# A change to a kernel

A Trainium2 kernel in Tile for eight cores. Each change is traced through the code before it is run; then its result is given, and at the end why.

## The kernel

This version passes the check below.

~~~python
from concourse import bass, mybir
from concourse.masks import make_identity
F32 = mybir.dt.float32
BF16 = mybir.dt.bfloat16
F16 = mybir.dt.float16
ALU = mybir.AluOpType
AF = mybir.ActivationFunctionType
P = 128
D = 1024
KT = 8
E = 8
R = 16
EPS = 1e-5
OFF = 1024.0
def input_shard_spec():
    return {
        "x": ("core_a", ("core_b", "hbm"), None),
        "ctx_4096": ("core_a", None, None),
    }
def kernel(tc, ins, outs):
    nc = tc.nc
    out = outs[0][:, :, :].flatten_outer_dims()
    x = ins["x"][:, :, :].flatten_outer_dims()
    ctx = ins["ctx_4096"][:, :, :].flatten_outer_dims()
    W, Bv = ins["L0_ffn_base_w"][:, :], ins["L0_ffn_base_b"]
    A = ins["L0_ffn_lora_A"][:, :, :].flatten_outer_dims()
    LB, G = ins["L0_ffn_lora_B"], ins["L0_ffn_gate_w"]
    sc = [ins[f"L0_xattn_{n}"] for n in ("x1_scale", "x1_zp", "x2_scale", "x2_zp")]
    with (
        tc.sbuf_pool(name="const", bufs=1) as cp,
        tc.sbuf_pool(name="work", bufs=1) as wp,
        tc.sbuf_pool(name="rot", bufs=3) as rp,
        tc.psum_pool(name="pst", bufs=3) as pst,
        tc.psum_pool(name="psm", bufs=1) as psm,
    ):
        scal = cp.tile([P, 4], BF16, name="scal")
        for i in range(4):
            nc.gpsimd.dma_start(scal[:, i : i + 1], sc[i][:].rearrange("(a b) -> a b", b=1).broadcast_to([P, 1]))
        xt = wp.tile([P, D], BF16, name="xt")
        nc.sync.dma_start(xt[:], x)
        ctxt = [wp.tile([P, D], BF16, name=f"ctx{k}") for k in range(KT)]
        wt = [wp.tile([P, D], BF16, name=f"w{k}") for k in range(KT)]
        for k in range(KT):
            (nc.sync if k % 2 else nc.scalar).dma_start(ctxt[k][:], ctx[k * P : (k + 1) * P, :])
        at = wp.tile([P, D], BF16, name="at")
        nc.sync.dma_start(at[:], A)
        gt = wp.tile([E, D], BF16, name="gt")
        nc.sync.dma_start(gt[:], G[:, :])
        bvt = wp.tile([1, D], BF16, name="bvt")
        nc.sync.dma_start(bvt[:], Bv[:].rearrange("(a b) -> a b", a=1))
        lbt = wp.tile([P, E, 8, R], BF16, name="lbt")
        nc.sync.dma_start(lbt[:], LB[:, :, :].rearrange("e (p j) r -> p e j r", j=8))
        for k in range(KT):
            (nc.sync if k % 2 else nc.scalar).dma_start(wt[k][:], W[k * P : (k + 1) * P, :])
        idh = cp.tile([P, P], F16, name="idh")
        make_identity(nc, idh[:])
        idb = cp.tile([P, P], BF16, name="idb")
        nc.vector.tensor_copy(idb[:], idh[:])
        onesc = cp.tile([P, 1], F16, name="onesc")
        nc.vector.memset(onesc[:], 1.0)
        onesr = cp.tile([1, P], BF16, name="onesr")
        nc.vector.memset(onesr[:], 1.0)
        epst = cp.tile([P, 1], F32, name="epst")
        nc.vector.memset(epst[:], EPS)
        sf = cp.tile([P, 4], F32, name="sf")
        nc.vector.tensor_copy(sf[:], scal[:])
        rs = cp.tile([P, 4], F32, name="rs")
        nc.vector.reciprocal(rs[:], sf[:])
        zo = cp.tile([P, 4], F32, name="zo")
        nc.vector.tensor_scalar(zo[:], sf[:], OFF, None, op0=ALU.add)
        cs = cp.tile([P, 1], F32, name="cs")
        nc.vector.tensor_mul(cs[:], sf[:, 0:1], sf[:, 2:3])
        rs1, z1o, rs2, z2o = rs[:, 0:1], zo[:, 1:2], rs[:, 2:3], zo[:, 3:4]
        def ln_scale(src, nm):
            st = cp.tile([P, 2, 6], F32, name=f"st{nm}")
            for h in range(2):
                nc.vector.bn_stats(st[:, h, :], src[:, h * 512 : (h + 1) * 512])
            mv = cp.tile([P, 2], F32, name=f"mv{nm}")
            nc.vector.bn_aggr(mv[:], st[:])
            sd = cp.tile([P, 1], F32, name=f"sd{nm}")
            nc.scalar.activation(sd[:], mv[:, 1:2], AF.Sqrt, bias=epst[:])
            rstd = cp.tile([P, 1], F32, name=f"rstd{nm}")
            nc.vector.reciprocal(rstd[:], sd[:])
            return mv[:, 0:1], rstd
        m1, rstd1 = ln_scale(xt, "1")
        a1 = cp.tile([P, 1], F32, name="a1")
        nc.vector.tensor_mul(a1[:], rstd1[:], rs1)
        b1 = cp.tile([P, 1], F32, name="b1")
        nc.vector.tensor_mul(b1[:], m1, a1[:])
        nc.vector.tensor_sub(b1[:], z1o, b1[:])
        q1 = wp.tile([P, D], F16, name="q1")
        nc.vector.tensor_scalar(q1[:], xt[:], a1[:], b1[:], op0=ALU.mult, op1=ALU.add)
        nc.vector.tensor_scalar(q1[:], q1[:], OFF, OFF + 255.0, op0=ALU.max, op1=ALU.min)
        q1T = wp.tile([P, KT, P], F16, name="q1T")
        tp = pst.tile([P, KT, P], F16, name="tp")
        for k in range(KT):
            nc.tensor.transpose(tp[:, k, :], q1[:, k * P : (k + 1) * P], idh[:])
        nc.vector.tensor_scalar(q1T[:], tp[:], z1o, None, op0=ALU.subtract)
        rsum = psm.tile([P, 1], F32, name="rsum")
        for k in range(KT):
            nc.tensor.matmul(rsum[:], q1T[:, k, :], onesc[:], start=k == 0, stop=k == KT - 1)
        corr = cp.tile([P, 1], F32, name="corr")
        nc.vector.tensor_mul(corr[:], z2o, cs[:])
        nc.vector.tensor_mul(corr[:], rsum[:], corr[:])
        xc = wp.tile([P, D], F32, name="xc")
        nc.vector.tensor_scalar(xc[:], xt[:], corr[:], None, op0=ALU.subtract)
        y = [psm.tile([P, 512], F32, name=f"y{h}") for h in range(2)]
        for k in range(KT):
            q2 = rp.tile([P, D], F16, name="q2")
            nc.vector.tensor_scalar(q2[:], ctxt[k][:], rs2, z2o, op0=ALU.mult, op1=ALU.add)
            nc.vector.tensor_scalar(q2[:], q2[:], OFF, OFF + 255.0, op0=ALU.max, op1=ALU.min)
            for h in range(2):
                nc.tensor.matmul(y[h][:], q1T[:, k, :], q2[:, h * 512 : (h + 1) * 512], start=k == 0, stop=k == KT - 1)
        WT = wp.tile([P, KT, D], BF16, name="WT")
        AT = wp.tile([P, KT, P + E], BF16, name="AT")
        BT = wp.tile([P, D], BF16, name="BT")
        tp = pst.tile([P, KT, P], BF16, name="tp")
        for k in range(KT):
            nc.tensor.transpose(tp[:, k, :], at[:, k * P : (k + 1) * P], idb[:])
        nc.scalar.copy(AT[:, :, 0:P], tp[:])
        tp = pst.tile([P, KT, P], BF16, name="tp")
        for k in range(KT):
            nc.tensor.transpose(tp[:, k, 0:E], gt[:, k * P : (k + 1) * P], idb[0:E, 0:E])
        nc.scalar.copy(AT[:, :, P:], tp[:, :, 0:E])
        tp = pst.tile([P, KT, P], BF16, name="tp")
        lb2 = wp.tile([P, 8, E, R], BF16, name="lb2")
        nc.gpsimd.tensor_copy(lb2[:].rearrange("p j e r -> p e j r"), lbt[:])
        for j in range(8):
            nc.tensor.transpose(tp[:, j, :], lb2[:, j].rearrange("p e r -> p (e r)"), idb[:])
        nc.scalar.copy(BT[:].rearrange("q (p j) -> q j p", j=8), tp[:])
        for o in range(KT):
            tp = pst.tile([P, KT, P], BF16, name="tp")
            for k in range(KT):
                nc.tensor.transpose(tp[:, k, :], wt[o][:, k * P : (k + 1) * P], idb[:])
            nc.scalar.copy(WT[:, :, o * P : (o + 1) * P], tp[:])
        bb = wp.tile([P, D], F32, name="bb")
        for h in range(2):
            z = psm.tile([P, 512], F32, name="z")
            nc.tensor.matmul(z[:], onesr[:], bvt[:, h * 512 : (h + 1) * 512], start=True, stop=True)
            nc.scalar.copy(bb[:, h * 512 : (h + 1) * 512], z[:])
        x2 = wp.tile([P, D], F32, name="x2")
        for h in range(2):
            s = slice(h * 512, (h + 1) * 512)
            nc.vector.scalar_tensor_tensor(x2[:, s], y[h][:], cs[:], xc[:, s], op0=ALU.mult, op1=ALU.add)
        m2, rstd2 = ln_scale(x2, "2")
        xn = wp.tile([P, D], BF16, name="xn")
        nc.vector.tensor_scalar(xn[:], x2[:], m2, rstd2[:], op0=ALU.subtract, op1=ALU.mult)
        nc.gpsimd.tensor_add(bb[:], bb[:], x2[:])
        xnT = wp.tile([P, KT, P], BF16, name="xnT")
        tp = pst.tile([P, KT, P], BF16, name="tp")
        for k in range(KT):
            nc.tensor.transpose(tp[:, k, :], xn[:, k * P : (k + 1) * P], idb[:])
        nc.vector.tensor_copy(xnT[:], tp[:])
        lg = psm.tile([P, P + E], F32, name="rsum")
        for k in range(KT):
            nc.tensor.matmul(lg[:], xnT[:, k, :], AT[:, k, :], start=k == 0, stop=k == KT - 1)
        o = [psm.tile([P, 512], F32, name=f"y{h}") for h in range(2)]
        for h in range(2):
            for k in range(KT):
                nc.tensor.matmul(o[h][:], xnT[:, k, :], WT[:, k, h * 512 : (h + 1) * 512], start=k == 0, stop=False)
        lgs = cp.tile([P, E], F32, name="lgs")
        nc.vector.tensor_copy(lgs[:], lg[:, P:])
        top = cp.tile([P, 8], F32, name="top")
        nc.vector.max(top[:], lgs[:])
        nm = cp.tile([P, 1], F32, name="nm")
        nc.vector.tensor_scalar(nm[:], top[:, 0:1], -1.0, None, op0=ALU.mult)
        ex = cp.tile([P, E], F32, name="ex")
        nc.scalar.activation(ex[:], lgs[:], AF.Exp, bias=nm[:])
        nc.vector.scalar_tensor_tensor(ex[:], lgs[:], top[:, 1:2], ex[:], op0=ALU.is_ge, op1=ALU.mult)
        den = cp.tile([P, 1], F32, name="den")
        nc.vector.tensor_reduce(den[:], ex[:], axis=mybir.AxisListType.X, op=ALU.add)
        nc.vector.reciprocal(den[:], den[:])
        nc.vector.tensor_scalar(ex[:], ex[:], den[:], 2.0, op0=ALU.mult, op1=ALU.mult)
        wl = cp.tile([P, E, R], BF16, name="wl")
        nc.vector.tensor_mul(wl[:], lg[:, 0:P].rearrange("p (e r) -> p e r", r=R), ex[:].unsqueeze(2).broadcast_to([P, E, R]))
        tpl = pst.tile([P, KT, P], BF16, name="tp")
        nc.tensor.transpose(tpl[:, 0, :], wl[:].rearrange("p e r -> p (e r)"), idb[:])
        wlT = cp.tile([P, P], BF16, name="wlT")
        nc.vector.tensor_copy(wlT[:], tpl[:, 0, :])
        mine = wp.tile([P, D], BF16, name="mine")
        for h in range(2):
            s = slice(h * 512, (h + 1) * 512)
            nc.tensor.matmul(o[h][:], wlT[:], BT[:, s], start=False, stop=True)
            nc.vector.tensor_add(mine[:, s], o[h][:], bb[:, s])
        every = wp.tile([P, 8, D], BF16, name="every")
        with tc.collective(replica_groups=[list(range(8))], shared_outs=[every[:]], sems=1) as cc:
            (recv,) = cc.sems
            cc.remote_dma_broadcast_einops(every[:], mine[:], remote_sem=recv, repeat="R p f -> S p R f")
            cc.wait_inc(recv, 16, acquire=[every[:]])
        nc.sync.dma_start(out.rearrange("(r p) f -> p r f", r=8), in_=every[:])
~~~

## The check

Each version is built for the chip and then run in the instruction-level simulator with its race detector on. The run must end, and the outputs must be finite and agree with the reference within bounds. A version can fail by a data race, a semaphore race, a deadlock, NaN or inf, wrong values, a read of memory that it has not written, or a refusal by the build. The simulator fills memory that was never written with NaN and refuses most reads of bytes that still belong to an earlier tile. Tile gives a tile its slot at its first write; tiles of one tag take their slots in the order in which the code first writes them, while other ready work may be reordered; a deadlock over slots is found when the kernel is built.

## Change 1, to the kernel above

~~~diff
--- before.py
+++ after.py
@@ -1,190 +1,320 @@
 from concourse import bass, mybir
+from concourse.libnrt import PhysicalAddress, get_dma_mask_from_physical, logical_to_physical_core_id
 from concourse.masks import make_identity
 F32 = mybir.dt.float32
 BF16 = mybir.dt.bfloat16
 F16 = mybir.dt.float16
 ALU = mybir.AluOpType
 AF = mybir.ActivationFunctionType
+ET = mybir.EngineType
 P = 128
 D = 1024
-KT = 8
 E = 8
 R = 16
 EPS = 1e-5
 OFF = 1024.0
+HALF = 512
 def input_shard_spec():
     return {
         "x": ("core_a", ("core_b", "hbm"), None),
         "ctx_4096": ("core_a", None, None),
     }
+def _phys(logical, arm):
+    return logical_to_physical_core_id(logical % 128, arm.node_id_4, trn_type="TRN2")
 def kernel(tc, ins, outs):
     nc = tc.nc
     out = outs[0][:, :, :].flatten_outer_dims()
     x = ins["x"][:, :, :].flatten_outer_dims()
     ctx = ins["ctx_4096"][:, :, :].flatten_outer_dims()
-    W, Bv = ins["L0_ffn_base_w"][:, :], ins["L0_ffn_base_b"]
+    W = ins["L0_ffn_base_w"][:, :]
+    Bv = ins["L0_ffn_base_b"]
     A = ins["L0_ffn_lora_A"][:, :, :].flatten_outer_dims()
-    LB, G = ins["L0_ffn_lora_B"], ins["L0_ffn_gate_w"]
+    LB, G = ins["L0_ffn_lora_B"][:, :, :], ins["L0_ffn_gate_w"][:, :]
     sc = [ins[f"L0_xattn_{n}"] for n in ("x1_scale", "x1_zp", "x2_scale", "x2_zp")]
+    v, s, g, pe, sy = nc.vector, nc.scalar, nc.gpsimd, nc.tensor, nc.sync
     with (
         tc.sbuf_pool(name="const", bufs=1) as cp,
         tc.sbuf_pool(name="work", bufs=1) as wp,
-        tc.sbuf_pool(name="rot", bufs=3) as rp,
         tc.psum_pool(name="pst", bufs=3) as pst,
         tc.psum_pool(name="psm", bufs=1) as psm,
     ):
-        scal = cp.tile([P, 4], BF16, name="scal")
-        for i in range(4):
-            nc.gpsimd.dma_start(scal[:, i : i + 1], sc[i][:].rearrange("(a b) -> a b", b=1).broadcast_to([P, 1]))
-        xt = wp.tile([P, D], BF16, name="xt")
-        nc.sync.dma_start(xt[:], x)
-        ctxt = [wp.tile([P, D], BF16, name=f"ctx{k}") for k in range(KT)]
-        wt = [wp.tile([P, D], BF16, name=f"w{k}") for k in range(KT)]
-        for k in range(KT):
-            (nc.sync if k % 2 else nc.scalar).dma_start(ctxt[k][:], ctx[k * P : (k + 1) * P, :])
-        at = wp.tile([P, D], BF16, name="at")
-        nc.sync.dma_start(at[:], A)
-        gt = wp.tile([E, D], BF16, name="gt")
-        nc.sync.dma_start(gt[:], G[:, :])
-        bvt = wp.tile([1, D], BF16, name="bvt")
-        nc.sync.dma_start(bvt[:], Bv[:].rearrange("(a b) -> a b", a=1))
-        lbt = wp.tile([P, E, 8, R], BF16, name="lbt")
-        nc.sync.dma_start(lbt[:], LB[:, :, :].rearrange("e (p j) r -> p e j r", j=8))
-        for k in range(KT):
-            (nc.sync if k % 2 else nc.scalar).dma_start(wt[k][:], W[k * P : (k + 1) * P, :])
-        idh = cp.tile([P, P], F16, name="idh")
-        make_identity(nc, idh[:])
-        idb = cp.tile([P, P], BF16, name="idb")
-        nc.vector.tensor_copy(idb[:], idh[:])
-        onesc = cp.tile([P, 1], F16, name="onesc")
-        nc.vector.memset(onesc[:], 1.0)
-        onesr = cp.tile([1, P], BF16, name="onesr")
-        nc.vector.memset(onesr[:], 1.0)
-        epst = cp.tile([P, 1], F32, name="epst")
-        nc.vector.memset(epst[:], EPS)
-        sf = cp.tile([P, 4], F32, name="sf")
-        nc.vector.tensor_copy(sf[:], scal[:])
-        rs = cp.tile([P, 4], F32, name="rs")
-        nc.vector.reciprocal(rs[:], sf[:])
-        zo = cp.tile([P, 4], F32, name="zo")
-        nc.vector.tensor_scalar(zo[:], sf[:], OFF, None, op0=ALU.add)
-        cs = cp.tile([P, 1], F32, name="cs")
-        nc.vector.tensor_mul(cs[:], sf[:, 0:1], sf[:, 2:3])
-        rs1, z1o, rs2, z2o = rs[:, 0:1], zo[:, 1:2], rs[:, 2:3], zo[:, 3:4]
-        def ln_scale(src, nm):
-            st = cp.tile([P, 2, 6], F32, name=f"st{nm}")
-            for h in range(2):
-                nc.vector.bn_stats(st[:, h, :], src[:, h * 512 : (h + 1) * 512])
-            mv = cp.tile([P, 2], F32, name=f"mv{nm}")
-            nc.vector.bn_aggr(mv[:], st[:])
-            sd = cp.tile([P, 1], F32, name=f"sd{nm}")
-            nc.scalar.activation(sd[:], mv[:, 1:2], AF.Sqrt, bias=epst[:])
-            rstd = cp.tile([P, 1], F32, name=f"rstd{nm}")
-            nc.vector.reciprocal(rstd[:], sd[:])
-            return mv[:, 0:1], rstd
-        m1, rstd1 = ln_scale(xt, "1")
-        a1 = cp.tile([P, 1], F32, name="a1")
-        nc.vector.tensor_mul(a1[:], rstd1[:], rs1)
-        b1 = cp.tile([P, 1], F32, name="b1")
-        nc.vector.tensor_mul(b1[:], m1, a1[:])
-        nc.vector.tensor_sub(b1[:], z1o, b1[:])
-        q1 = wp.tile([P, D], F16, name="q1")
-        nc.vector.tensor_scalar(q1[:], xt[:], a1[:], b1[:], op0=ALU.mult, op1=ALU.add)
-        nc.vector.tensor_scalar(q1[:], q1[:], OFF, OFF + 255.0, op0=ALU.max, op1=ALU.min)
-        q1T = wp.tile([P, KT, P], F16, name="q1T")
-        tp = pst.tile([P, KT, P], F16, name="tp")
-        for k in range(KT):
-            nc.tensor.transpose(tp[:, k, :], q1[:, k * P : (k + 1) * P], idh[:])
-        nc.vector.tensor_scalar(q1T[:], tp[:], z1o, None, op0=ALU.subtract)
-        rsum = psm.tile([P, 1], F32, name="rsum")
-        for k in range(KT):
-            nc.tensor.matmul(rsum[:], q1T[:, k, :], onesc[:], start=k == 0, stop=k == KT - 1)
-        corr = cp.tile([P, 1], F32, name="corr")
-        nc.vector.tensor_mul(corr[:], z2o, cs[:])
-        nc.vector.tensor_mul(corr[:], rsum[:], corr[:])
-        xc = wp.tile([P, D], F32, name="xc")
-        nc.vector.tensor_scalar(xc[:], xt[:], corr[:], None, op0=ALU.subtract)
-        y = [psm.tile([P, 512], F32, name=f"y{h}") for h in range(2)]
-        for k in range(KT):
-            q2 = rp.tile([P, D], F16, name="q2")
-            nc.vector.tensor_scalar(q2[:], ctxt[k][:], rs2, z2o, op0=ALU.mult, op1=ALU.add)
-            nc.vector.tensor_scalar(q2[:], q2[:], OFF, OFF + 255.0, op0=ALU.max, op1=ALU.min)
-            for h in range(2):
-                nc.tensor.matmul(y[h][:], q1T[:, k, :], q2[:, h * 512 : (h + 1) * 512], start=k == 0, stop=k == KT - 1)
-        WT = wp.tile([P, KT, D], BF16, name="WT")
-        AT = wp.tile([P, KT, P + E], BF16, name="AT")
-        BT = wp.tile([P, D], BF16, name="BT")
-        tp = pst.tile([P, KT, P], BF16, name="tp")
-        for k in range(KT):
-            nc.tensor.transpose(tp[:, k, :], at[:, k * P : (k + 1) * P], idb[:])
-        nc.scalar.copy(AT[:, :, 0:P], tp[:])
-        tp = pst.tile([P, KT, P], BF16, name="tp")
-        for k in range(KT):
-            nc.tensor.transpose(tp[:, k, 0:E], gt[:, k * P : (k + 1) * P], idb[0:E, 0:E])
-        nc.scalar.copy(AT[:, :, P:], tp[:, :, 0:E])
-        tp = pst.tile([P, KT, P], BF16, name="tp")
-        lb2 = wp.tile([P, 8, E, R], BF16, name="lb2")
-        nc.gpsimd.tensor_copy(lb2[:].rearrange("p j e r -> p e j r"), lbt[:])
-        for j in range(8):
-            nc.tensor.transpose(tp[:, j, :], lb2[:, j].rearrange("p e r -> p (e r)"), idb[:])
-        nc.scalar.copy(BT[:].rearrange("q (p j) -> q j p", j=8), tp[:])
-        for o in range(KT):
-            tp = pst.tile([P, KT, P], BF16, name="tp")
-            for k in range(KT):
-                nc.tensor.transpose(tp[:, k, :], wt[o][:, k * P : (k + 1) * P], idb[:])
-            nc.scalar.copy(WT[:, :, o * P : (o + 1) * P], tp[:])
-        bb = wp.tile([P, D], F32, name="bb")
-        for h in range(2):
-            z = psm.tile([P, 512], F32, name="z")
-            nc.tensor.matmul(z[:], onesr[:], bvt[:, h * 512 : (h + 1) * 512], start=True, stop=True)
-            nc.scalar.copy(bb[:, h * 512 : (h + 1) * 512], z[:])
-        x2 = wp.tile([P, D], F32, name="x2")
-        for h in range(2):
-            s = slice(h * 512, (h + 1) * 512)
-            nc.vector.scalar_tensor_tensor(x2[:, s], y[h][:], cs[:], xc[:, s], op0=ALU.mult, op1=ALU.add)
-        m2, rstd2 = ln_scale(x2, "2")
-        xn = wp.tile([P, D], BF16, name="xn")
-        nc.vector.tensor_scalar(xn[:], x2[:], m2, rstd2[:], op0=ALU.subtract, op1=ALU.mult)
-        nc.gpsimd.tensor_add(bb[:], bb[:], x2[:])
-        xnT = wp.tile([P, KT, P], BF16, name="xnT")
-        tp = pst.tile([P, KT, P], BF16, name="tp")
-        for k in range(KT):
-            nc.tensor.transpose(tp[:, k, :], xn[:, k * P : (k + 1) * P], idb[:])
-        nc.vector.tensor_copy(xnT[:], tp[:])
-        lg = psm.tile([P, P + E], F32, name="rsum")
-        for k in range(KT):
-            nc.tensor.matmul(lg[:], xnT[:, k, :], AT[:, k, :], start=k == 0, stop=k == KT - 1)
-        o = [psm.tile([P, 512], F32, name=f"y{h}") for h in range(2)]
-        for h in range(2):
-            for k in range(KT):
-                nc.tensor.matmul(o[h][:], xnT[:, k, :], WT[:, k, h * 512 : (h + 1) * 512], start=k == 0, stop=False)
-        lgs = cp.tile([P, E], F32, name="lgs")
-        nc.vector.tensor_copy(lgs[:], lg[:, P:])
-        top = cp.tile([P, 8], F32, name="top")
-        nc.vector.max(top[:], lgs[:])
-        nm = cp.tile([P, 1], F32, name="nm")
-        nc.vector.tensor_scalar(nm[:], top[:, 0:1], -1.0, None, op0=ALU.mult)
-        ex = cp.tile([P, E], F32, name="ex")
-        nc.scalar.activation(ex[:], lgs[:], AF.Exp, bias=nm[:])
-        nc.vector.scalar_tensor_tensor(ex[:], lgs[:], top[:, 1:2], ex[:], op0=ALU.is_ge, op1=ALU.mult)
-        den = cp.tile([P, 1], F32, name="den")
-        nc.vector.tensor_reduce(den[:], ex[:], axis=mybir.AxisListType.X, op=ALU.add)
-        nc.vector.reciprocal(den[:], den[:])
-        nc.vector.tensor_scalar(ex[:], ex[:], den[:], 2.0, op0=ALU.mult, op1=ALU.mult)
-        wl = cp.tile([P, E, R], BF16, name="wl")
-        nc.vector.tensor_mul(wl[:], lg[:, 0:P].rearrange("p (e r) -> p e r", r=R), ex[:].unsqueeze(2).broadcast_to([P, E, R]))
-        tpl = pst.tile([P, KT, P], BF16, name="tp")
-        nc.tensor.transpose(tpl[:, 0, :], wl[:].rearrange("p e r -> p (e r)"), idb[:])
-        wlT = cp.tile([P, P], BF16, name="wlT")
-        nc.vector.tensor_copy(wlT[:], tpl[:, 0, :])
-        mine = wp.tile([P, D], BF16, name="mine")
-        for h in range(2):
-            s = slice(h * 512, (h + 1) * 512)
-            nc.tensor.matmul(o[h][:], wlT[:], BT[:, s], start=False, stop=True)
-            nc.vector.tensor_add(mine[:, s], o[h][:], bb[:, s])
-        every = wp.tile([P, 8, D], BF16, name="every")
-        with tc.collective(replica_groups=[list(range(8))], shared_outs=[every[:]], sems=1) as cc:
-            (recv,) = cc.sems
-            cc.remote_dma_broadcast_einops(every[:], mine[:], remote_sem=recv, repeat="R p f -> S p R f")
-            cc.wait_inc(recv, 16, acquire=[every[:]])
-        nc.sync.dma_start(out.rearrange("(r p) f -> p r f", r=8), in_=every[:])
+        def col(nm, n=1, dt=F32):
+            return cp.tile([P, n], dt, name=nm)
+        ev = [wp.tile([P, 8, 512], BF16, name=f"ev{h}") for h in range(2)]
+        res = [wp.tile([P, 8, 512], BF16, name=f"res{h}") for h in range(2)]
+        mine = [wp.tile([P, 512], BF16, name=f"mine{h}") for h in range(2)]
+        with (
+            tc.manual_schedule(),
+            tc.collective(
+                replica_groups=[list(range(8))],
+                shared_outs=[ev[0][:], ev[1][:], res[0][:], res[1][:]],
+                sems=6,
+            ) as cc,
+        ):
+            scal = col("scal", 4, BF16)
+            xt = wp.tile([P, D], BF16, name="xt")
+            cv = ctx.rearrange("(h p j) n -> p h j n", h=2, j=4)
+            ct = [wp.tile([P, 2, D], BF16, name=f"ct{c}") for c in range(4)]
+            wsh = wp.tile([P, D], BF16, name="wsh")
+            at = wp.tile([P, D], BF16, name="at")
+            gt = wp.tile([E, D], BF16, name="gt")
+            bvt = wp.tile([1, D], BF16, name="bvt")
+            lbt = wp.tile([64, E, 256], BF16, name="lbt")
+            def load_ctx(c):
+                sy.dma_start(ct[c][:], cv[:, c // 2, (c % 2) * 2 : (c % 2) * 2 + 2, :])
+            for h in range(2):
+                sy.dma_start(xt[:, h * HALF : (h + 1) * HALF], x[:, h * HALF : (h + 1) * HALF])
+            load_ctx(0)
+            for i in range(4):
+                sy.dma_start(scal[:, i : i + 1], sc[i][:].rearrange("(a b) -> a b", b=1).broadcast_to([P, 1]))
+            load_ctx(1)
+            pid = nc.scalar.partition_id()
+            Wv = W.rearrange("(h r q) d -> h r q d", h=2, q=64)
+            for h in range(2):
+                s.dma_start(
+                    wsh[h * 64 : (h + 1) * 64, :],
+                    Wv[h, bass.ds(pid, 1)].rearrange("r q d -> (r q) d"),
+                )
+            load_ctx(2)
+            load_ctx(3)
+            sy.dma_start(at[:], A)
+            sy.dma_start(gt[:], G)
+            sy.dma_start(lbt[:], LB.rearrange("e (p j) r -> p e (j r)", j=16))
+            sy.dma_start(bvt[:], Bv[:].rearrange("(a b) -> a b", a=1))
+            zt = cp.tile([P, HALF], BF16, name="zt")
+            v.memset(zt[:], 0.0)
+            onesc = col("onesc", 1, F16)
+            v.memset(onesc[:], 1.0)
+            onesr = cp.tile([1, P], BF16, name="onesr")
+            v.memset(onesr[:], 1.0)
+            nhalf = col("nhalf")
+            v.memset(nhalf[:], -0.5)
+            warm = col("warm")
+            s.activation(warm[:], nhalf[:], AF.Sigmoid)
+            idh = cp.tile([P, P], F16, name="idh")
+            make_identity(nc, idh[:])
+            idb = cp.tile([P, P], BF16, name="idb")
+            v.tensor_copy(idb[:], idh[:])
+            dummy = psm.tile([P, HALF], F32, name="o0")
+            for _ in range(9):
+                pe.matmul(dummy[:], zt[:, 0:P], zt[:], start=True, stop=True)
+            st1 = cp.tile([P, 2, 6], F32, name="st1")
+            for h in range(2):
+                v.bn_stats(st1[:, h, :], xt[:, h * HALF : (h + 1) * HALF])
+            mv1 = col("mv1", 2)
+            v.bn_aggr(mv1[:], st1[:])
+            ve1 = col("ve1")
+            g.tensor_scalar(ve1[:], mv1[:, 1:2], 1.0, EPS, op0=ALU.mult, op1=ALU.add)
+            rstd1 = col("rstd1")
+            g.tensor_tensor(rstd1[:], ve1[:], nhalf[:], op=ALU.pow)
+            sf = col("sf", 4)
+            v.tensor_copy(sf[:], scal[:])
+            rs = col("rs", 4)
+            v.reciprocal(rs[:], sf[:])
+            zo = col("zo", 4)
+            v.tensor_scalar(zo[:], sf[:], OFF, None, op0=ALU.add)
+            rs1, z1o, rs2, z2o = rs[:, 0:1], zo[:, 1:2], rs[:, 2:3], zo[:, 3:4]
+            a1 = col("a1")
+            v.tensor_mul(a1[:], rstd1[:], rs1)
+            nb1 = col("nb1")
+            v.tensor_scalar(nb1[:], mv1[:, 0:1], a1[:], z1o, op0=ALU.mult, op1=ALU.subtract)
+            cs = col("cs")
+            g.tensor_mul(cs[:], sf[:, 0:1], sf[:, 2:3])
+            rcs = col("rcs")
+            g.tensor_mul(rcs[:], rs1, rs2)
+            hib = col("hib", 1, BF16)
+            g.tensor_copy(hib[:], rcs[:])
+            hif = col("hif")
+            g.tensor_copy(hif[:], hib[:])
+            lof = col("lof")
+            g.tensor_sub(lof[:], rcs[:], hif[:])
+            Lhi = cp.tile([P, P], BF16, name="Lhi")
+            g.tensor_scalar(Lhi[:], idb[:], hif[:], 0.0, op0=ALU.mult, op1=ALU.add)
+            Llo = cp.tile([P, P], BF16, name="Llo")
+            g.tensor_scalar(Llo[:], idb[:], lof[:], 0.0, op0=ALU.mult, op1=ALU.add)
+            ncz = col("ncz")
+            g.tensor_mul(ncz[:], cs[:], z2o)
+            q1 = wp.tile([P, D], F16, name="q1")
+            q1T = wp.tile([P, 2, 4, P], F16, name="q1T")
+            for h in range(2):
+                sl = slice(h * HALF, (h + 1) * HALF)
+                v.tensor_scalar(q1[:, sl], xt[:, sl], a1[:], nb1[:], op0=ALU.mult, op1=ALU.subtract)
+                v.tensor_scalar(q1[:, sl], q1[:, sl], OFF, OFF + 255.0, op0=ALU.max, op1=ALU.min)
+                tp = pst.tile([P, 4, P], F16, name="tp")
+                for j in range(4):
+                    pe.transpose(tp[:, j, :], q1[:, bass.ds(h * HALF + j, P, step=4)], idh[:])
+                if h == 0:
+                    v.tensor_scalar(q1T[:, h], tp[:], z1o, None, op0=ALU.subtract)
+                    tph = tp
+                else:
+                    nz1 = col("nz1")
+                    g.tensor_scalar(nz1[:], z1o, -1.0, 0.0, op0=ALU.mult, op1=ALU.add)
+                    s.activation(q1T[:, h], tp[:], AF.Identity, bias=nz1[:])
+            y = [psm.tile([P, HALF], F32, name=f"y{h}") for h in range(2)]
+            for h in range(2):
+                sl = slice(h * HALF, (h + 1) * HALF)
+                pe.matmul(y[h][:], Lhi[:], xt[:, sl], start=True, stop=False)
+                pe.matmul(y[h][:], Llo[:], xt[:, sl], start=False, stop=False)
+            tpw = pst.tile([P, 8, P], BF16, name="tp")
+            for k in range(8):
+                pe.transpose(tpw[:, k, :], wsh[:, k * P : (k + 1) * P], idb[:])
+            sh = wp.tile([P, 2, 8, 64], BF16, name="sh")
+            for h in range(2):
+                s.copy(sh[:, h], tpw[:, :, h * 64 : (h + 1) * 64])
+            rsumb = psm.tile([P, P + E], F32, name="sm")
+            rsum = rsumb[:, 0:1]
+            for k in range(8):
+                pe.matmul(rsum, q1T[:, k // 4, k % 4, :], onesc[:], start=k == 0, stop=k == 7)
+            for h in range(2):
+                inc = cc.remote_dma_broadcast_einops(
+                    ev[h][:],
+                    sh[:, h].rearrange("p k q -> p (k q)"),
+                    remote_sem=cc.sems[h],
+                    repeat="R p f -> S p R f",
+                )
+                cc.wait_inc(cc.sems[h], inc, acquire=[ev[h][:]])
+            corr = col("corr")
+            v.tensor_mul(corr[:], rsum, ncz[:])
+            ncorr = col("ncorr")
+            v.tensor_scalar(ncorr[:], corr[:], -1.0, None, op0=ALU.mult)
+            q2 = [wp.tile([P, 2, D], F16, name=f"q2_{c}") for c in range(4)]
+            nrs = rs2
+            for c in range(4):
+                for t in range(2):
+                    if t == 1 or c == 0:
+                        s.activation(q2[c][:, t], ct[c][:, t], AF.Identity, scale=rs2, bias=z2o)
+                    else:
+                        v.tensor_scalar(q2[c][:, t], ct[c][:, t], rs2, z2o, op0=ALU.mult, op1=ALU.add)
+                    v.tensor_scalar(q2[c][:, t], q2[c][:, t], OFF, OFF + 255.0, op0=ALU.max, op1=ALU.min)
+                    last = c == 3 and t == 1
+                    for h in range(2):
+                        pe.matmul(
+                            y[h][:],
+                            q1T[:, c // 2, (c % 2) * 2 + t, :],
+                            q2[c][:, t, h * HALF : (h + 1) * HALF],
+                            start=False,
+                            stop=last,
+                        )
+                if c == 2:
+                    tpa = pst.tile([P, 8, P], BF16, name="tp")
+                    for k in range(8):
+                        pe.transpose(tpa[:, k, :], at[:, k * P : (k + 1) * P], idb[:])
+                    tpg = pst.tile([P, 8, E], BF16, name="tp")
+                    for k in range(8):
+                        pe.transpose(tpg[:, k, :], gt[:, k * P : (k + 1) * P], idb[0:E, 0:E])
+            lb2 = wp.tile([64, 16, E, R], BF16, name="lb2")
+            g.tensor_copy(
+                lb2[:].rearrange("p j e r -> p e j r"),
+                lbt[:].rearrange("p e (j r) -> p e j r", r=R),
+            )
+            junk = wp.tile([P, HALF], BF16, name="junk")
+            ss = col("ss", 2)
+            v.tensor_scalar(junk[:], y[0][:], 1.0, None, op0=ALU.mult, op1=ALU.add, accum_out=ss[:, 0:1])
+            junk2 = wp.tile([P, HALF], BF16, name="junk2")
+            s.activation(junk2[:], y[1][:], AF.Identity, accum_out=ss[:, 1:2])
+            nmean = col("nmean")
+            v.tensor_scalar(nmean[:], ss[:, 0:1], ss[:, 1:2], -1.0 / D, op0=ALU.add, op1=ALU.mult)
+            xn = wp.tile([P, D], BF16, name="xn")
+            v.tensor_scalar(xn[:, 0:HALF], y[0][:], nmean[:], None, op0=ALU.add)
+            s.activation(xn[:, HALF:], y[1][:], AF.Identity, bias=nmean[:])
+            xnT = wp.tile([P, 8, P], BF16, name="xnT")
+            AT = wp.tile([P, 8, P + E], BF16, name="AT")
+            s.copy(AT[:, :, 0:P], tpa[:])
+            s.copy(AT[:, :, P:], tpg[:])
+            for h in range(2):
+                tp = pst.tile([P, 4, P], BF16, name="tp")
+                for k in range(4):
+                    pe.transpose(tp[:, k, :], xn[:, (h * 4 + k) * P : (h * 4 + k + 1) * P], idb[:])
+                v.tensor_copy(xnT[:, h * 4 : h * 4 + 4], tp[:])
+            vv = col("vv", 2)
+            for h in range(2):
+                s.activation(junk2[:], y[h][:], AF.Square, bias=nmean[:], accum_out=vv[:, h : h + 1])
+            ecs = col("ecs")
+            g.tensor_mul(ecs[:], rcs[:], rcs[:])
+            g.tensor_scalar(ecs[:], ecs[:], EPS, 0.0, op0=ALU.mult, op1=ALU.add)
+            vs = col("vs")
+            g.tensor_add(vs[:], vv[:, 0:1], vv[:, 1:2])
+            g.tensor_scalar(vs[:], vs[:], 1.0 / D, ecs[:], op0=ALU.mult, op1=ALU.add)
+            rstd = col("rstd")
+            g.tensor_tensor(rstd[:], vs[:], nhalf[:], op=ALU.pow)
+            rstd2 = col("rstd2")
+            v.tensor_scalar(rstd2[:], rstd[:], 2.0, None, op0=ALU.mult)
+            nrstd = col("nrstd")
+            v.tensor_scalar(nrstd[:], rstd[:], -1.0, None, op0=ALU.mult)
+            lg = psm.tile([P, P + E], F32, name="sm")
+            for k in range(8):
+                pe.matmul(lg[:], xnT[:, k, :], AT[:, k, :], start=k == 0, stop=k == 7)
+            o = [psm.tile([P, HALF], F32, name=f"o{h}") for h in range(2)]
+            BT = wp.tile([P, D], BF16, name="BT")
+            tpb = pst.tile([P, 16, 64], BF16, name="tp")
+            for j in range(16):
+                pe.transpose(tpb[:, j, :], lb2[:, j].rearrange("p e r -> p (e r)"), idb[0:64, 0:64])
+            s.copy(BT[:].rearrange("q (p j) -> q j p", j=16), tpb[:])
+            bb = wp.tile([P, D], F32, name="bb")
+            x2b = wp.tile([P, D], F32, name="x2b")
+            def mm2(h):
+                evv = ev[h][:].rearrange("p r (k q) -> p k r q", q=64)
+                for k in range(8):
+                    pe.matmul(o[h][:], xnT[:, k, :], evv[:, k], start=k == 0, stop=False)
+            mm2(0)
+            for h in range(2):
+                sl = slice(h * HALF, (h + 1) * HALF)
+                z = pst.tile([P, HALF], F32, name="tp")
+                pe.matmul(z[:], onesr[:], bvt[:, sl], start=True, stop=True)
+                s.activation(x2b[:, sl], y[h][:], AF.Identity, scale=cs[:], bias=ncorr[:])
+                v.tensor_add(x2b[:, sl], x2b[:, sl], z[:])
+            top = col("top", 8)
+            v.max(top[:], lg[:, P:])
+            nb = col("nb")
+            v.tensor_scalar(nb[:], top[:, 0:1], top[:, 1:2], nrstd[:], op0=ALU.add, op1=ALU.mult)
+            sg = col("sg", E)
+            s.activation(sg[:], lg[:, P:], AF.Sigmoid, scale=rstd2[:], bias=nb[:])
+            wm = col("wm", E)
+            v.scalar_tensor_tensor(wm[:], lg[:, P:], top[:, 1:2], sg[:], op0=ALU.is_ge, op1=ALU.mult)
+            wl = cp.tile([P, E, R], BF16, name="wl")
+            v.scalar_tensor_tensor(
+                wl[:],
+                lg[:, 0:P].rearrange("p (e r) -> p e r", r=R),
+                2.0,
+                wm[:].unsqueeze(2).broadcast_to([P, E, R]),
+                op0=ALU.mult,
+                op1=ALU.mult,
+            )
+            tpl = pst.tile([P, P], BF16, name="tp")
+            pe.transpose(tpl[:], wl[:].rearrange("p e r -> p (e r)"), idb[:])
+            wlT = cp.tile([P, P], BF16, name="wlT")
+            v.tensor_copy(wlT[:], tpl[:])
+            pe.matmul(o[0][:], wlT[:], BT[:, 0:HALF], start=False, stop=True)
+            v.scalar_tensor_tensor(mine[0][:], o[0][:], rstd[:], x2b[:, 0:HALF], op0=ALU.mult, op1=ALU.add)
+            mm2(1)
+            pe.matmul(o[1][:], wlT[:], BT[:, HALF:], start=False, stop=True)
+            v.scalar_tensor_tensor(mine[1][:], o[1][:], rstd[:], x2b[:, HALF:], op0=ALU.mult, op1=ALU.add)
+            outv = out.rearrange("(r p) f -> p r f", p=P)
+            for arm in tc.SwitchCoreId([ET.Pool, ET.SP]):
+                me = arm.logical % 8
+                base = arm.logical - me
+                if me:
+                    dst = _phys(base, arm)
+                    mask = get_dma_mask_from_physical(arm.pa.phys, dst)
+                    pa = PhysicalAddress.from_phys(dst)
+                    for h in range(2):
+                        cc.remote_dma(
+                            res[h][:, me, :],
+                            mine[h][:],
+                            remote_sem=cc.sems[2 + 2 * h + (me >= 4)],
+                            pid=pa.pnc,
+                            routing_id=pa.rid,
+                            dma_engine_mask=mask,
+                        )
+                else:
+                    incs = [0, 0]
+                    for r in range(1, 8):
+                        m = get_dma_mask_from_physical(_phys(base + r, arm), arm.pa.phys)
+                        incs[r >= 4] += m.bit_count()
+                    for h in range(2):
+                        sy.dma_start(outv[:, 0, h * HALF : (h + 1) * HALF], mine[h][:])
+                        cc.wait_inc(cc.sems[2 + 2 * h], incs[0], acquire=[res[h][:, 1:4]])
+                        sy.dma_start(outv[:, 1:4, h * HALF : (h + 1) * HALF], res[h][:, 1:4])
+                    for h in range(2):
+                        cc.wait_inc(cc.sems[3 + 2 * h], incs[1], acquire=[res[h][:, 4:8]])
+                        sy.dma_start(outv[:, 4:8, h * HALF : (h + 1) * HALF], res[h][:, 4:8])
~~~

### Trace

1. Hunks, in the diff's order.
- Imports, `HALF`, `_phys`; `KT` is removed, as is pool `rot`.
- Tiles `ev`, `res` (two each, [P,8,512] BF16) and `mine` (two, [P,512]); one `tc.manual_schedule()`, one collective with `sems=6`.
- Loads: `ct` replaces `ctxt` under a new row order; each core loads 128 rows of W into `wsh`; `scal` moves to the sync queue.
- Tag `o0` holds nine dummy matmuls. Rsqrt becomes `ALU.pow` on the Pool engine.
- `Lhi`/`Llo` add the residual into `y`; `sh` is broadcast into `ev`; the second norm is deferred to the end; softmax becomes a sigmoid.
- The output is gathered on the core with `me == 0`, through `res` and sems 2 to 5.

2. PSUM banks. `psm` tags are `o0`, `y0`, `y1`, `sm`, `o1`: five banks of at most 2 KiB. `pst` has one tag `tp` with three slots; its largest tiles, such as [P,8,P] BF16 and [P,512] F32, are 2048 bytes. Total 8 banks, which is all of PSUM and no more.

3. Slots of `tp`, in write order: q1 h0, q1 h1, `tpw`, `tpa`, `tpg`, xn h0, xn h1, `tpb`, z0, z1, `tpl`. Can a slot cycle arise under fixed order? `tpa` needs q1 h0 freed by the vector subtract; `tpg` needs q1 h1 freed by the Identity activation; both lie far earlier. xn h0 needs `tpw` freed by the two `sh` copies. xn h1 needs `tpa` freed by `s.copy(AT[:, :, 0:P], tpa[:])`. That copy is printed before the xn transposes, and the scalar work ahead of it (`junk2`, `xn[:, HALF:]`) needs only `y` and `nmean`. `tpb` needs `tpg` freed by the next copy. z0 and z1 need the two `xnT` copies on the vector engine. `tpl` needs the `BT` copy. Each release precedes its next user and depends on nothing later, so no cycle.

4. Shared tags. The dummy writes `o0` and has no reader; `o[0]` comes later on the same engine. `rsumb` in `sm` is read last by `corr`, before `lg` writes. Accumulation groups: `y[h]` starts with `Lhi` (start=True), continues with `Llo` and eight k-steps, and stops at `c == 3 and t == 1`. The transposes and rsum between them write other banks. By the Trainium skill's PSUM page a start clears only its own bank, so the open `y` groups survive. `o[0]` stays open across z0 and z1, which sit in `pst` banks.

5. Context order. `cv` takes row h*512 + p*4 + j. `ct[0]` holds h=0, j=0,1; `ct[1]` j=2,3; `ct[3]` h=1, j=2,3. The transpose takes `q1[:, bass.ds(h * HALF + j, P, step=4)]`, so column h*512 + j + 4p. For c=0,t=0 both are 4p; for c=2,t=1 both are 513+4p; for c=3,t=1 both are 515+4p, ending at 1023. The contraction index agrees in every trip and stays inside 1024.

6. Residual algebra. `Lhi + Llo` approximates diag(1/(s1*s2)) with two BF16 parts. Hence y = x/cs + q1c@q2, and `x2b = cs*y + ncorr` with ncorr = -rsum*z2o*cs. This is the old x2. `hif`, `lof` and `idb` are written earlier on the Pool and vector engines and are in SBUF. FP32 sums in the low millions lose fractions of a unit, then get multiplied by a small cs; the old form rounded a product of the same size.

7. Norm deferred. The per-row constant corr drops out of y minus its mean. `ss` holds both half sums, `nmean` = -(sum)/D. `vv` is the sum of squares about the mean, and `ecs` = EPS*rcs². So rstd = (var_y + EPS/cs²)^-0.5, and (y-mean)*rstd equals the normalised x2. Unscaled `xn` in BF16 has the same relative error as before.

8. Gate. Does the sigmoid replace the top-two softmax? For logit t0: sigmoid(2r*t0 - r(t0+t1)) = sigmoid(r(t0-t1)); for t1, the complement. The two weights sum to one, and `is_ge` zeroes the others. The factor 2.0 is kept in `wl`. Since `lg[:, 0:P]` lacks rstd, `wl` lacks it also, and `mine = o*rstd + x2b` applies it once to both base and LoRA terms. The bias enters through z into `x2b`, outside rstd. Correct.

9. Weight shards. Core pid loads rows h*512 + pid*64 + q into `wsh[h*64+q]`. `tpw[d,k,h*64+q]` goes to `sh[:,h,k,q]`, then `ev[h][p,R,k*64+q]`. `evv[:, k]` walks r then q: column r*64+q of half h, so the original output column. Middle trip r=3: columns 192..255, from rows 192..255 of the half. The moving operand is [P,8,64] against an output [P,512]; the counts are both 512. Whether the builder wants equal ranks is not printed.

10. LoRA B. `lbt` has d = p*16+j, p up to 63; sixteen [64,128] transposes with `idb[0:64, 0:64]` fill `tpb` as 16*64*2 = 2048 bytes. `BT` stores at p*16+j. Consistent.

11. Operand legality. Pool instructions read `mv1`, `idb`, `rcs`, `vv`, `lbt`: all SBUF. Vector instructions with two tensors have at most one in PSUM: `rsum` with `ncz`, `lg` with `sg`, `lg` with `wm`, `o` with `x2b`, `x2b` with z. Scalar pointers are F32. Narrow PSUM writes are only transposes, with even unit-step runs. `scal` now goes over a sync DMA, and the DMA page says a cast needs the Pool queue. The source dtype is not printed; the other inputs reach BF16 tiles by sync or scalar DMAs, which suggests BF16 here too. `bb` is declared and never accessed, so nothing is read from it.

12. Broadcast waits. Half h uses `cc.sems[h]` alone, waits for the returned `inc`, then acquires `ev[h]`, which `mm2(h)` reads. If that wait stalls the Pool queue, what do the peers' sends need? `wsh`, `idb`, `Lhi`, `Llo` and `nz1` all precede the waits; `lb2`, `ecs` and `vs` come after and feed no send. No cycle between cores.

13. Gather. Core 3 sends `res[h][:, 3, :]` on sem 2+2h; core 4 on 3+2h; core 7 likewise. The root waits `incs[0]` on sems 2 and 4 (r=1..3) and `incs[1]` on 3 and 5 (r=4..7). Each is the sum of bit counts from the same source and destination pair that the sender gives to the mask. The wait asks for the whole total, so no subset of senders can meet it. Slot 0 is sent from `mine` directly, and slots 1:4 and 4:8 are acquired before being read. The halves use separate semaphores and no sem is reused.

14. Who writes the output? Before, every core wrote all 1024 rows of its `out`; now only `me == 0` does. If the check read each core's output, seven would be unwritten. The printed lines do not state which copies are read. The root covers rows 0, 1:4 and 4:8 in both halves, complete.

15. Same-bank reads: `xn[:, 0:HALF]` on vector and Square on scalar both read `y[0]`; fixed ordering does not remove the dependency tracking that serialises engines on one bank. SBUF use is on the order of 100 KiB, well under the limit.

16. Weighing. Algebra, indices, slots and semaphore totals all close. The riskiest new access is the root's read of `res[h][:, 4:8]`, closed by `cc.wait_inc(cc.sems[3 + 2 * h], incs[1], ...)`. What remains is the output being written by one core alone, and builder rules on operand ranks; neither is shown to be broken. The forecast is a pass.

Verdict before the run: it passes the check (chance of passing: 72 in 100).

### Result

The version passed the check.

## Why change 1 passed

A near version was refused by the build:

~~~text
ValueError: Not enough space for pool "psm" with 12 kb per partition, max_allocated=0 in MemoryType.PSUM. There was 5 banks left
Pool allocated at kernel.py:47
~~~

From that version to this one:

~~~diff
--- before.py
+++ after.py
@@ -162,7 +162,8 @@
             for h in range(2):
                 s.copy(sh[:, h], tpw[:, :, h * 64 : (h + 1) * 64])
-            rsum = psm.tile([P, 1], F32, name="sm")
+            rsumb = psm.tile([P, P + E], F32, name="sm")
+            rsum = rsumb[:, 0:1]
             for k in range(8):
-                pe.matmul(rsum[:], q1T[:, k // 4, k % 4, :], onesc[:], start=k == 0, stop=k == 7)
+                pe.matmul(rsum, q1T[:, k // 4, k % 4, :], onesc[:], start=k == 0, stop=k == 7)
             for h in range(2):
                 inc = cc.remote_dma_broadcast_einops(
@@ -173,4 +174,8 @@
                 )
                 cc.wait_inc(cc.sems[h], inc, acquire=[ev[h][:]])
+            corr = col("corr")
+            v.tensor_mul(corr[:], rsum, ncz[:])
+            ncorr = col("ncorr")
+            v.tensor_scalar(ncorr[:], corr[:], -1.0, None, op0=ALU.mult)
             q2 = [wp.tile([P, 2, D], F16, name=f"q2_{c}") for c in range(4)]
             nrs = rs2
@@ -237,8 +242,7 @@
             nrstd = col("nrstd")
             v.tensor_scalar(nrstd[:], rstd[:], -1.0, None, op0=ALU.mult)
-            lg = psm.tile([P, P + E], F32, name="sm2")
+            lg = psm.tile([P, P + E], F32, name="sm")
             for k in range(8):
                 pe.matmul(lg[:], xnT[:, k, :], AT[:, k, :], start=k == 0, stop=k == 7)
-            bt = psm.tile([P, HALF], F32, name="o0")
             o = [psm.tile([P, HALF], F32, name=f"o{h}") for h in range(2)]
             BT = wp.tile([P, D], BF16, name="BT")
@@ -247,8 +251,4 @@
                 pe.transpose(tpb[:, j, :], lb2[:, j].rearrange("p e r -> p (e r)"), idb[0:64, 0:64])
             s.copy(BT[:].rearrange("q (p j) -> q j p", j=16), tpb[:])
-            corr = col("corr")
-            v.tensor_mul(corr[:], rsum[:], ncz[:])
-            ncorr = col("ncorr")
-            v.tensor_scalar(ncorr[:], corr[:], -1.0, None, op0=ALU.mult)
             bb = wp.tile([P, D], F32, name="bb")
             x2b = wp.tile([P, D], F32, name="x2b")
~~~

The tightest place is PSUM. The Trainium skill gives 8 banks of 2 KiB per partition. The pool `pst` has `bufs=3` and its one tag `tp`, whose largest tiles are 2048 bytes, so it takes three banks. `psm` then has exactly five for its tags `o0`, `y0`, `y1`, `sm` and `o1`.

The near version named the logits tile `name="sm2"`. That made a sixth `psm` tag: 6 × 2 KiB is the message's "12 kb", against its "5 banks left". The passing line `lg = psm.tile([P, P + E], F32, name="sm")` puts the logits in the row sum's slot. The deleted `bt` carried the existing name `o0`, so removing it saved no tag.

Sharing the slot needs the row sum to be finished first. `v.tensor_mul(corr[:], rsum, ncz[:])` now stands before `lg` is written. In the near version it stood after the `lg` matmuls. Renaming the tag while leaving that read in its old place was not run; it would likely leave `lg` waiting on a later reader.

The deciding rule is one bank per PSUM tag and buffer, for tiles of at most 2 KiB per partition. The bank geometry comes from the skill page and the refusal from the message. The pass shows the simulator's verdict only.

On a chip. No chip run of this version is shown, and a pass in the simulator leaves that open.

The trace in hindsight. The forecast was right. Step 2 decided it: five `psm` banks plus three `pst` banks is eight. Step 4 added that `rsumb` is "read last by `corr`, before `lg` writes".

Step 12 is false in "`lb2`, `ecs` and `vs` come after and feed no send". `lb2` reaches `mine` through `BT`, and `ecs` and `vs` reach it through `rstd`; `cc.remote_dma` sends `mine[h]`. They feed no broadcast. Its supposed stall does not arise either: by default `cc.wait_inc` holds no engine.

The "low millions" in step 6 and the source dtype in step 11 were guesses. Step 13 assumed that a send adds its mask's bit count. The result settles, for this check, the operand ranks of step 9 and the single writing core of step 14.

To carry over. When a change adds or renames PSUM tags, count tags times `bufs` over every pool open at once against eight banks, where each tile is at most 2 KiB per partition. Where two tiles share a slot, check that the last read of the first stands before the first write of the second.
